# A change to a kernel

A Trainium2 kernel in Tile for eight cores. Each change is traced through the code before it is run; then its result is given, and at the end why.

## The inputs

From the reference program:

~~~python
kernel_name = 'mk_flamingo_gated_d1_seqx_r8_fe298c'
~~~

The reference program's inputs, by name, type and shape, before any split over the cores:

~~~text
x: bfloat16 [32, 56, 256]
ctx_2048: bfloat16 [32, 1500, 256]
g_xattn: bfloat16 [1]
g_ffn: bfloat16 [1]
L0_xattn_Wq: bfloat16 [256, 256]
L0_xattn_Wk: bfloat16 [256, 256]
L0_xattn_Wv: bfloat16 [256, 256]
L0_ffn_W_gate: bfloat16 [16, 256]
L0_ffn_W_qkv: bfloat16 [768, 256]
~~~

## The kernel

This version passes the check below.

~~~python
import concourse.bass as bass
import concourse.tile as tile
from concourse import mybir
BF = mybir.dt.bfloat16
F32 = mybir.dt.float32
U32 = mybir.dt.uint32
ACTF = mybir.ActivationFunctionType
ALU = mybir.AluOpType
AX = mybir.AxisListType
ENG = mybir.EngineType
NB = 4
NT = 56
D = 256
CT = 125
NCH = 12
NC = NB * NCH
GROUPS = [(4 * i, 4) for i in range(12)]
NG = len(GROUPS)
LOC = {}
for _g, (_a, _n) in enumerate(GROUPS):
    for _k in range(_n):
        LOC[_a + _k] = (_g, _k)
SC8 = 8 ** -0.5
SUM_LO, SUM_HI = 2.0 ** -60, 2.0 ** 60
GS = 18
def input_shard_spec():
    ax = ("core_a", "core_b", "hbm")
    return {"x": (ax, None, None), "ctx_2048": (ax, None, None)}
def kernel(tc, ins, outs):
    with tc.manual_schedule(engines={ENG.PE, ENG.Activation, ENG.DVE, ENG.Pool}):
        body(tc, ins, outs)
def body(tc, ins, outs):
    nc = tc.nc
    x, ctx = ins["x"], ins["ctx_2048"]
    out = outs[0]
    Wq, Wk, Wv = ins["L0_xattn_Wq"], ins["L0_xattn_Wk"], ins["L0_xattn_Wv"]
    Wg, Wqkv = ins["L0_ffn_W_gate"], ins["L0_ffn_W_qkv"]
    with (
        tc.sbuf_pool(name="const", bufs=1) as cp,
        tc.sbuf_pool(name="work", bufs=2) as wp,
        tc.psum_pool(name="ps_s", bufs=3) as psS,
        tc.psum_pool(name="ps_x", bufs=1) as psX,
        tc.psum_pool(name="ps_y", bufs=1) as psY,
    ):
        nc.scalar.preload_act_table_set("natural_log_exp_and_others")
        ident = cp.tile([128, 128], BF, name="ident")
        nc.gpsimd.memset(ident[:], 1.0)
        nc.gpsimd.affine_select(out=ident[:], in_=ident[:], pattern=[[-1, 128]], compare_op=ALU.is_equal,
                                fill=0.0, base=0, channel_multiplier=1)
        ctT = [cp.tile([128, 2, 512], BF, name=f"ctT{G}") for G in range(NG)]
        xx = cp.tile([128, 2, D], BF, name="xx")
        xt = [xx[:, p] for p in range(2)]
        w_r = cp.tile([128, 2, 2, D], BF, name="w_r")
        wq_n = cp.tile([128, 2, D], BF, name="wq_n")
        wkvT = cp.tile([128, 2, 4, 128], BF, name="wkvT")
        wqT = cp.tile([128, 2, 2, 128], BF, name="wqT")
        w2T = cp.tile([128, 2, 6, 128], BF, name="w2T")
        wgT = cp.tile([128, 2, 16], BF, name="wgT")
        gx = cp.tile([128, 2], BF, name="gx")
        nc.vector.memset(xx[:], 0.0)
        warm = cp.tile([128, 512], BF, name="warm")
        nc.vector.memset(warm[:], 0.0)
        x_v = x[:].rearrange("(p b) n d -> b n p d", b=2)
        ctx_f = ctx[:].rearrange("b n d -> (b n) d")
        c_s = [500 * G // 16 * 16 for G in range(NG)]
        def load_ctx(G):
            nc.sync.dma_start_transpose(out=ctT[G][:], in_=ctx_f[c_s[G]:c_s[G] + 512])
        nc.scalar.dma_start(out=xx[0:NT], in_=x_v[0])
        nc.scalar.dma_start(out=xx[64:64 + NT], in_=x_v[1])
        nc.scalar.dma_start(out=wq_n[:], in_=Wq[:].rearrange("(h i) c -> i h c", i=128))
        load_ctx(0)
        nc.sync.dma_start_transpose(out=w_r[:, 0], in_=Wk[:])
        nc.sync.dma_start_transpose(out=w_r[:, 1], in_=Wv[:])
        nc.gpsimd.dma_start(out=gx[:, 0:1], in_=ins["g_xattn"][:].unsqueeze(0).to_broadcast([128, 1]))
        nc.gpsimd.dma_start(out=gx[:, 1:2], in_=ins["g_ffn"][:].unsqueeze(0).to_broadcast([128, 1]))
        for G in range(1, NG):
            load_ctx(G)
        nc.sync.dma_start_transpose(out=w2T[:].rearrange("p c k n -> p c (k n)"), in_=Wqkv[:])
        nc.sync.dma_start_transpose(out=wgT[:], in_=Wg[:])
        eps6 = cp.tile([128, 1], F32, name="eps6")
        nc.vector.memset(eps6[:], 1e-6)
        eps5 = cp.tile([128, 1], F32, name="eps5")
        nc.vector.memset(eps5[:], 1e-5)
        bm4 = cp.tile([128, 2, 2], BF, name="bm4")
        bm16 = cp.tile([128, 8], BF, name="bm16")
        with nc.allow_low_precision(reason="exact 0/1 masks"):
            nc.vector.tensor_reduce(bm4[:], ident[:].rearrange("p (j g d i) -> p g i j d", j=4, g=2, i=2), AX.XY, ALU.add)
            nc.vector.tensor_reduce(bm16[:], ident[:].rearrange("p (a d) -> p a d", a=8), AX.X, ALU.add)
        kT = [cp.tile([128, 2, n, 128], BF, name=f"kT{g}") for g, (_, n) in enumerate(GROUPS)]
        kv = [cp.tile([CT, n, 32, GS], BF, name=f"kv{g}") for g, (_, n) in enumerate(GROUPS)]
        for g in range(NG):
            nc.vector.memset(kv[g][:, :, 16:32, 16:17], 1.0)
        NP = 5
        P = [cp.tile([128, 32, 64], BF, name=f"P{i}") for i in range(NP)]
        for t in P:
            nc.gpsimd.memset(t[:, :, NT:64], 0.0)
        for g in range(NG):
            nc.gpsimd.memset(kT[g][:, :, :, CT:128], 0.0)
        bm4f = cp.tile([128, 4, NT], BF, name="bm4f")
        nc.gpsimd.tensor_copy(bm4f[:], bm4[:].rearrange("p g i -> p (g i)").unsqueeze(2).to_broadcast([128, 4, NT]))
        bm16f = cp.tile([128, 8, NT], BF, name="bm16f")
        nc.gpsimd.tensor_copy(bm16f[:], bm16[:].unsqueeze(2).to_broadcast([128, 8, NT]))
        qbd = [cp.tile([128, 2, 4, NT], BF, name=f"qbd{b}") for b in range(NB)]
        att = [cp.tile([128, 32, 8], F32, name=f"att{p}") for p in range(2)]
        for p in range(2):
            nc.gpsimd.memset(att[p][:], 0.0)
        acc = [cp.tile([128, 16, 17], F32, name=f"acc{b}") for b in range(NB)]
        def S_(shape, dt, nm):
            return psS.tile(shape, dt, name=nm, tag="s")
        def X(shape, dt, nm):
            return psX.tile(shape, dt, name=nm, tag="x")
        def Y(shape, dt, nm):
            return psY.tile(shape, dt, name=nm, tag="y")
        def warm_up(ps, n):
            for _ in range(n):
                nc.tensor.matmul(ps[:], ident[:], warm[:], start=True, stop=True, skip_group_check=True)
        wps = Y([128, 512], F32, "warm")
        warm_up(wps, 6)
        def rsqrt_(dst, src, scale, epst, n, tag):
            t = wp.tile([128, n], F32, name="rs" + tag)
            p = src.shape[0]
            nc.scalar.activation(t[0:p], src, ACTF.Ln, bias=epst[0:p], scale=scale)
            nc.scalar.activation(dst, t[0:p], ACTF.Exp, scale=-0.5)
        def qpath(p, alloc, evac):
            st = wp.tile([128, 6], F32, name="stq")
            mv = wp.tile([128, 2], F32, name="mvq")
            nc.vector.bn_stats(st[:], xt[p])
            nc.vector.bn_aggr(mv[:], st[:])
            yield
            rstd = wp.tile([128, 1], F32, name="rstdq")
            rsqrt_(rstd[:], mv[:, 1:2], 1.0, eps5, 1, "lnq")
            if p == 1:
                yield
            h = wp.tile([128, D], BF, name="hq")
            nc.vector.tensor_scalar(h[:], xt[p], mv[:, 0:1], rstd[:], ALU.subtract, ALU.mult)
            yield
            ps = alloc([128, 2, 128], BF, "hT")
            for c in range(2):
                nc.tensor.transpose(ps[:, c, :], h[:, 128 * c:128 * c + 128], ident[:])
            hT = wp.tile([128, 2, 128], BF, name="hTq")
            evac(hT[:], ps[:])
            yield
            ps = alloc([128, 2, 8, 8, 2], F32, "qps")
            for c in range(2):
                nc.tensor.matmul(ps[:], hT[:, c, :], wqT[:, :, c], start=(c == 0), stop=(c == 1))
            q = wp.tile([128, 16, 8, 2], F32, name="q_f", bufs=1)
            sq = wp.tile([128, 16, 8, 2], F32, name="q_sq", bufs=1)
            pq = ps[:].rearrange("p h g d i -> p (h g) d i")
            if p == 0:
                nc.scalar.activation(sq[:], pq, ACTF.Square)
                nc.vector.tensor_copy(q[:], pq)
            else:
                nc.vector.tensor_copy(q[:], pq)
                nc.gpsimd.tensor_tensor(sq[:], q[:], q[:], ALU.mult)
                yield
            ss = wp.tile([128, 16, 2], F32, name="q_ss")
            nc.vector.tensor_reduce(ss[:], sq[:].rearrange("p g d i -> p g i d"), AX.X, ALU.add)
            yield
            r = wp.tile([128, 16, 2], F32, name="q_r")
            rsqrt_(r[:].rearrange("p g i -> p (g i)"), ss[:].rearrange("p g i -> p (g i)"), 0.125, eps6, 32, "q")
            yield
            qh = wp.tile([128, 16, 8, 2], BF, name="q_h")
            (nc.vector if p == 0 else nc.gpsimd).tensor_tensor(
                qh[:], q[:], r[:].unsqueeze(2).to_broadcast([128, 16, 8, 2]), ALU.mult)
            yield
            pt = alloc([128, 2, 128], BF, "qT")
            qf = qh[:].rearrange("p g d i -> p (g d i)")
            for c in range(2):
                nc.tensor.transpose(pt[:, c, :], qf[:, 128 * c:128 * c + 128], ident[:])
            qT = wp.tile([128, 2, 128], BF, name="qT_sb")
            evac(qT[:], pt[:])
            for b2 in range(2):
                b = 2 * p + b2
                for c in range(2):
                    nc.vector.tensor_tensor(
                        qbd[b][:, c], qT[:, c, 64 * b2:64 * b2 + NT].unsqueeze(1).to_broadcast([128, 4, NT]),
                        bm4f[:], ALU.mult)
                if b == 0:
                    yield
            yield
        rss, kns = {}, {}
        def ctk(u, c):
            G, k = LOC[u]
            o = 500 * G - c_s[G] + CT * k
            return ctT[G][:, c, o:o + CT]
        def kv_out(u):
            G, k = LOC[u]
            if G not in rss:
                rss[G] = wp.tile([CT, GROUPS[G][1], 16, 2], F32, name="kss", bufs=3)
            return G, k
        def st_KV(u, alloc=None, mode="pool"):
            G, k = kv_out(u)
            ps = (alloc or X)([128, 32, 16], F32, "kvp")
            for c in range(2):
                nc.tensor.matmul(ps[0:CT], ctk(u, c), wkvT[:, c], start=(c == 0), stop=(c == 1))
            kk = kv[G][:, k, 0:16, 0:16]
            sq = wp.tile([CT, 16, 8, 2], F32, name="ksq", bufs=2)
            if mode == "act":
                nc.scalar.activation(sq[:].rearrange("p g d i -> p g (d i)"), ps[0:CT, 0:16], ACTF.Square)
                nc.vector.tensor_copy(kk, ps[0:CT, 0:16])
                nc.vector.tensor_reduce(rss[G][:, k], sq[:].rearrange("p g d i -> p g i d"), AX.X, ALU.add)
                return lambda: nc.scalar.copy(kv[G][:, k, 16:32, 0:16], ps[0:CT, 16:32])
            if mode.startswith("evac"):
                nc.scalar.copy(kv[G][:, k, :, 0:16], ps[0:CT])
            else:
                nc.vector.tensor_copy(kv[G][:, k, :, 0:16], ps[0:CT])
            nc.gpsimd.tensor_tensor(sq[:].rearrange("p g d i -> p g (d i)"), kk, kk, ALU.mult)
            if mode.endswith("last"):
                return lambda: nc.vector.tensor_reduce(rss[G][:, k], sq[:].rearrange("p g d i -> p g i d"),
                                                       AX.X, ALU.add)
            t1 = wp.tile([CT, 16, 4, 2], F32, name="kt1", bufs=2)
            nc.gpsimd.tensor_tensor(t1[:], sq[:, :, 0:4], sq[:, :, 4:8], ALU.add)
            t2 = wp.tile([CT, 16, 2, 2], F32, name="kt2", bufs=2)
            nc.gpsimd.tensor_tensor(t2[:], t1[:, :, 0:2], t1[:, :, 2:4], ALU.add)
            nc.gpsimd.tensor_tensor(rss[G][:, k], t2[:, :, 0], t2[:, :, 1], ALU.add)
        def st_KV2(u, mode):
            G, k = kv_out(u)
            ps = S_([128, 2, 512], F32, "kvp2")
            for e in range(2):
                for c in range(2):
                    nc.tensor.matmul(ps[0:CT, e], ctk(u + e, c), wkvT[:, c], start=(c == 0), stop=(c == 1))
            sq = wp.tile([CT, 2, 16, 8, 2], F32, name="ksq2", bufs=2)
            pv = ps[0:CT].rearrange("p e (g d) -> p e g d", d=16)
            dst = kv[G][:, k:k + 2, :, 0:16]
            if mode == "act":
                nc.scalar.activation(sq[:].rearrange("p e g d i -> p e (g d i)"), ps[0:CT, :, 0:256], ACTF.Square)
            def evac():
                if u == 2:
                    nc.vector.tensor_copy(kv[G][:, k:k + 2, 0:16, 0:16], pv[:, :, 0:16])
                    nc.scalar.copy(kv[G][:, k:k + 2, 16:32, 0:16], pv[:, :, 16:32])
                else:
                    nc.scalar.copy(dst, pv)
                if mode == "pool":
                    kk = kv[G][:, k:k + 2, 0:16, 0:16]
                    nc.gpsimd.tensor_tensor(sq[:].rearrange("p e g d i -> p e g (d i)"), kk, kk, ALU.mult)
            def red():
                nc.vector.tensor_reduce(
                    rss[G][:, k:k + 2].rearrange("p e g i -> p (e g) i"), sq[:].rearrange("p e g d i -> p (e g) i d"),
                    AX.X, ALU.add)
            return evac, red
        rts = {}
        lns = {}
        def st_LN(G):
            n = GROUPS[G][1]
            lns[G] = wp.tile([CT, n * 32], F32, name="rsk")
            nc.scalar.activation(lns[G][:], rss[G][:].rearrange("p k g i -> p (k g i)"), ACTF.Ln, bias=eps6[0:CT],
                                 scale=0.125)
        def st_EX(G):
            rts[G] = wp.tile([CT, GROUPS[G][1], 16, 2], BF, name="kr_r", bufs=3)
            nc.scalar.activation(rts[G][:].rearrange("p k g i -> p (k g i)"), lns[G][:], ACTF.Exp, scale=-0.5)
        def st_LE(G):
            st_LN(G)
            st_EX(G)
        def st_mul(G):
            n = GROUPS[G][1]
            kn = wp.tile([CT, n, 16, 8, 2], BF, name="kn", bufs=2)
            kns[G] = kn
            for k in range(n):
                nc.vector.tensor_tensor(
                    kn[:, k], kv[G][:, k, 0:16, 0:16].rearrange("p g (d i) -> p g d i", i=2),
                    rts[G][:, k].unsqueeze(2).to_broadcast([CT, 16, 8, 2]), ALU.mult)
        def st_kT(G, alloc=None, evac=None):
            c0, n = GROUPS[G]
            ps = (alloc or Y)([128, 2, n, 128], BF, "kTp")
            for k in range(n):
                kf = kns[G][:, k].rearrange("p g d i -> p (g d i)")
                for h in range(2):
                    nc.tensor.transpose(ps[:, h, k, 0:CT], kf[:, 128 * h:128 * h + 128], ident[0:CT, 0:CT])
            (evac or nc.vector.tensor_copy)(kT[G][:, :, :, 0:CT], ps[:, :, :, 0:CT])
        pairs = {}
        def st_S(c):
            b = c // NCH
            pr = [psS.tile([128, 2, 512], F32, name="s", tag="s") for _ in range(2)]
            pairs[c] = pr
            for h in range(2):
                for j in range(4):
                    sl = slice(32 * j, 32 * j + 32)
                    nc.tensor.matmul(pr[j // 2][:, j % 2, 224 * h:224 * h + 224], kT[LOC[c][0]][sl, h, LOC[c][1]],
                                     qbd[b][sl, h].rearrange("p a n -> p (a n)"), start=(h == 0), stop=True,
                                     skip_group_check=True)
        def st_E(c, t):
            Pt = P[c % NP]
            nc.scalar.activation(
                Pt[:, 16 * t:16 * t + 16, 0:NT].rearrange("p (j s) n -> p j s n", j=2),
                pairs[c][t][:, :, 0:448].rearrange("p j (s n) -> p j s n", n=NT), ACTF.Exp, scale=SC8)
        def st_PV(c, n=2, alloc=None):
            b = c // NCH
            ps = (alloc or Y)([128, 16, 17], F32, "pv")
            first = True
            for cc in range(c, c + n):
                Pt = P[cc % NP]
                for j in range(4):
                    for h in range(2):
                        for g2 in range(2):
                            sidx = (j * 2 + h) * 2 + g2
                            gp = 8 * h + 2 * j + g2
                            nc.tensor.matmul(ps[:, gp], Pt[0:CT, 2 * sidx:2 * sidx + 2].rearrange("p a n -> p (a n)"),
                                             kv[LOC[cc][0]][:, LOC[cc][1], 16 + gp, 0:17], start=first,
                                             stop=(cc == c + n - 1),
                                             skip_group_check=True)
                            first = False
            if c % NCH == 0:
                nc.vector.tensor_copy(acc[b][:], ps[:])
            else:
                nc.vector.tensor_tensor(acc[b][:], ps[:], acc[b][:], ALU.add)
        def finish(b):
            p, b2 = b // 2, b % 2
            rec = wp.tile([128, 16], F32, name="rec")
            nc.vector.reciprocal(rec[:], acc[b][:, :, 16])
            av = att[p][:].rearrange("p (g two) d -> p g two d", two=2)
            for o in range(2):
                nc.vector.tensor_tensor(
                    av[64 * b2:64 * b2 + NT, :, o, :], acc[b][64 * o:64 * o + NT, :, 8 * o:8 * o + 8],
                    rec[64 * o:64 * o + NT].unsqueeze(2).to_broadcast([NT, 16, 8]), ALU.mult)
        tg = cp.tile([128, 2], F32, name="tg")
        cmask = cp.tile([128, 8, NT], BF, name="cmask")
        iota16 = cp.tile([128, 16], F32, name="iota16")
        ebuf = cp.tile([128, 16, 64], BF, name="ebuf")
        vbd = [cp.tile([128, 2, 17], BF, name=f"vbd{b2}") for b2 in range(2)]
        def gates():
            gs = cp.tile([128, 2], F32, name="gs")
            nc.gpsimd.tensor_scalar(gs[:], gx[:], 0.0, 2.0, ALU.is_ge, ALU.mult)
            nc.gpsimd.tensor_scalar(gs[:], gs[:], -1.0, None, ALU.add)
            ga = cp.tile([128, 2], F32, name="ga")
            nc.gpsimd.tensor_tensor(ga[:], gx[:], gs[:], ALU.mult)
            yield
            ge = cp.tile([128, 2], F32, name="ge")
            nc.scalar.activation(ge[:], ga[:], ACTF.Exp, scale=-2.0)
            gl = cp.tile([128, 2], F32, name="gl")
            nc.scalar.activation(gl[:], ge[:], ACTF.Ln, bias=1.0)
            gd = cp.tile([128, 2], F32, name="gd")
            nc.scalar.activation(gd[:], gl[:], ACTF.Exp, scale=-1.0)
            yield
            gn = cp.tile([128, 2], F32, name="gn")
            nc.gpsimd.tensor_scalar(gn[:], ge[:], -1.0, 1.0, ALU.mult, ALU.add)
            nc.gpsimd.tensor_tensor(gn[:], gn[:], gs[:], ALU.mult)
            nc.gpsimd.tensor_tensor(tg[:], gn[:], gd[:], ALU.mult)
            yield
        def ffn_memsets():
            nc.gpsimd.memset(cmask[:], 0.0)
            for b2 in range(2):
                sl = slice(64 * b2, 64 * b2 + 64)
                nc.gpsimd.affine_select(out=cmask[sl], in_=cmask[sl], pattern=[[0, 8], [-1, NT]],
                                        compare_op=ALU.is_ge, fill=-1e30, base=0, channel_multiplier=1)
            nc.gpsimd.iota(iota16[:], pattern=[[1, 16]], base=0, channel_multiplier=0,
                           allow_small_or_imprecise_dtypes=True)
            nc.gpsimd.memset(ebuf[:], 0.0)
            nc.gpsimd.memset(rmask[:], 0.0)
            for b2 in range(2):
                nc.gpsimd.memset(rmask[64 * b2:64 * b2 + NT], 1.0)
                nc.gpsimd.memset(vbd[b2][:], 0.0)
                for o in range(2):
                    nc.gpsimd.memset(vbd[b2][64 * o:64 * o + 64, o, 16:17], 1.0)
        def ffn(p, res):
            x1 = wp.tile([128, D], F32, name="x1")
            nc.vector.scalar_tensor_tensor(x1[:], att[p][:].rearrange("p h d -> p (h d)"), tg[:, 0:1], xt[p],
                                           ALU.mult, ALU.add)
            st = wp.tile([128, 6], F32, name="stf")
            mv = wp.tile([128, 2], F32, name="mvf")
            nc.vector.bn_stats(st[:], x1[:])
            nc.vector.bn_aggr(mv[:], st[:])
            yield
            rstd = wp.tile([128, 1], F32, name="rstdf")
            rsqrt_(rstd[:], mv[:, 1:2], 1.0, eps5, 1, "lnf")
            yield
            hb = wp.tile([128, D], BF, name="hf")
            nc.vector.tensor_scalar(hb[:], x1[:], mv[:, 0:1], rstd[:], ALU.subtract, ALU.mult)
            yield
            ps = X([128, 2, 128], BF, "hT")
            for c in range(2):
                nc.tensor.transpose(ps[:, c, :], hb[:, 128 * c:128 * c + 128], ident[:])
            hT = wp.tile([128, 2, 128], BF, name="hTf")
            nc.vector.tensor_copy(hT[:], ps[:])
            yield
            tail = p == 1
            AX_, AY_ = (S_, S_) if tail else (X, Y)
            if tail:
                pg = X([128, 16], F32, "pgate")
                pq = Y([128, 2, 128], F32, "pqT")
            pkv = AX_([128, 2, 16, 16], F32, "pkv")
            if tail:
                pas = [S_([128, 448], F32, "pa") for _ in range(2)]
            def mm_gate():
                for c in range(2):
                    nc.tensor.matmul(pg[:], hT[:, c], wgT[:, c], start=(c == 0), stop=(c == 1), skip_group_check=True)
            def mm_q():
                for h in range(2):
                    for c in range(2):
                        nc.tensor.matmul(pq[:, h], w2T[:, c, h], hT[:, c], start=(c == 0), stop=(c == 1),
                                         skip_group_check=True)
            def mm_kv(k0, k1):
                for c in range(2):
                    nc.tensor.matmul(pkv[:, k0:k1], hT[:, c], w2T[:, c, 2 + 2 * k0:2 + 2 * k1], start=(c == 0 and k0 == 0),
                                     stop=(c == 1), skip_group_check=True)
            def mm_mask(h):
                nc.tensor.matmul(pas[h][:], ident[:], cmask[:], start=True, stop=False, skip_group_check=True)
            if tail:
                mm_gate()
                mm_kv(0, 1)
                mm_q()
                mm_kv(1, 2)
                mm_mask(0)
                mm_mask(1)
            else:
                mm_kv(0, 2)
                yield
                pgq = Y([128, 272], F32, "pgq")
                pg, pq = pgq[:, 256:272], pgq[:, 0:256].rearrange("p (h n) -> p h n", h=2)
                mm_gate()
                mm_q()
            lg = wp.tile([128, 16], F32, name="lg")
            nc.vector.tensor_copy(lg[:], pg[:])
            mx = wp.tile([128, 8], F32, name="mx")
            nc.vector.max(mx[:], lg[:])
            mi = wp.tile([128, 8], U32, name="mi")
            nc.vector.max_index(mi[:], mx[:], lg[:])
            nmx = wp.tile([128, 1], F32, name="nmx")
            nc.vector.tensor_scalar(nmx[:], mx[:, 0:1], -1.0, None, ALU.mult)
            mif = wp.tile([128, 1], F32, name="mif")
            nc.vector.tensor_copy(mif[:], mi[:, 0:1])
            qTf = wp.tile([128, 2, 128], BF, name="qTf")
            if p == 0:
                nc.vector.tensor_copy(qTf[:], pq[:])
            else:
                nc.scalar.copy(qTf[:], pq[:])
            oh = wp.tile([128, 16], F32, name="oh")
            nc.vector.tensor_scalar(oh[:], iota16[:], mif[:], None, ALU.is_equal)
            tmp = wp.tile([128, 2, 16, 16], F32, name="ktmp", bufs=1)
            sel = wp.tile([128, 2, 16], F32, name="sel")
            def select(kq):
                nc.vector.tensor_tensor(tmp[:, kq], pkv[:, kq].rearrange("p h d -> p d h"),
                                        oh[:].unsqueeze(1).to_broadcast([128, 16, 16]), ALU.mult)
                nc.vector.tensor_reduce(sel[:, kq], tmp[:, kq], AX.X, ALU.add)
            select(0)
            krep = wp.tile([128, 8, 16], BF, name="krep")
            nc.vector.tensor_copy(krep[:], sel[:, 0:1, :].to_broadcast([128, 8, 16]))
            yield
            eg = wp.tile([128, 16], F32, name="eg")
            se = wp.tile([128, 1], F32, name="se")
            nc.scalar.activation(eg[:], lg[:], ACTF.Exp, bias=nmx[:], accum_out=se[:])
            yield
            pkT = Y([128, 128], BF, "pkT")
            nc.tensor.transpose(pkT[:], krep[:].rearrange("p a d -> p (a d)"), ident[:])
            kTs = wp.tile([128, 128], BF, name="kTs")
            nc.vector.tensor_copy(kTs[:], pkT[:])
            kbd = wp.tile([128, 2, 8, NT], BF, name="kbd", bufs=1)
            for b2 in range(2):
                nc.vector.tensor_tensor(
                    kbd[:, b2], kTs[:, 64 * b2:64 * b2 + NT].unsqueeze(1).to_broadcast([128, 8, NT]),
                    bm16f[:], ALU.mult)
            select(1)
            top1 = wp.tile([128, 1], F32, name="top1")
            nc.vector.reciprocal(top1[:], se[:])
            yield
            if not tail:
                pas = [alloc([128, 448], F32, "pa") for alloc in (X, Y)]
                mm_mask(0)
                mm_mask(1)
            for h in range(2):
                for b2 in range(2):
                    sl = slice(64 * b2, 64 * b2 + 64)
                    nc.tensor.matmul(pas[h][sl], qTf[:, h, sl], kbd[:, b2], start=False, stop=True,
                                     skip_group_check=True)
            for b2 in range(2):
                sl = slice(64 * b2, 64 * b2 + 64)
                for o in range(2):
                    nc.gpsimd.tensor_scalar(vbd[b2][64 * o:64 * o + 64, o, 0:16], sel[sl, 1], top1[sl], None, ALU.mult)
            am = wp.tile([128, 2, 8], F32, name="am")
            asb = wp.tile([128, 2, 8, NT], F32, name="asb", bufs=1)
            def soft(h):
                nc.scalar.activation(ebuf[:, 8 * h:8 * h + 8, 0:NT], asb[:, h], ACTF.Exp, scale=0.25)
            for h in range(2):
                pav = pas[h][:].rearrange("p (h k) -> p h k", k=NT)
                nc.vector.tensor_reduce(am[:, h], pav, AX.X, ALU.max)
                nc.vector.tensor_tensor(asb[:, h], pav, am[:, h].unsqueeze(2).to_broadcast([128, 8, NT]), ALU.subtract)
                if p == 1:
                    soft(h)
            yield
            if p == 0:
                soft(0)
                soft(1)
            yield
            ev = ebuf[:].rearrange("p (j two) k -> p j (two k)", two=2)
            eT = wp.tile([128, 8, 128], BF, name="eT", bufs=1)
            for h in range(2):
                if h == 0 or tail:
                    pe = (X, Y)[h]([128, 8, 128], BF, "pe")
                for j in range(4 * h, 4 * h + 4):
                    nc.tensor.transpose(pe[:, j], ev[:, j], ident[:])
                nc.vector.tensor_copy(eT[:, 4 * h:4 * h + 4], pe[:, 4 * h:4 * h + 4])
            yield
            py = (S_ if tail else Y)([128, 8, 34], F32, "py")
            for j in range(8):
                for b2 in range(2):
                    sl = slice(64 * b2, 64 * b2 + 64)
                    nc.tensor.matmul(py[sl, j], eT[:, j, sl], vbd[b2][:].rearrange("p o e -> p (o e)"),
                                     start=True, stop=True)
            pyv = py[:].rearrange("p j (o e) -> p (j o) e", o=2)
            ry = wp.tile([128, 16], F32, name="ry")
            nc.vector.reciprocal(ry[:], pyv[:, :, 16])
            yn = wp.tile([128, 16, 16], F32, name="yn")
            nc.vector.tensor_tensor(yn[:], pyv[:, :, 0:16], ry[:].unsqueeze(2).to_broadcast([128, 16, 16]), ALU.mult)
            xo = xos[:, p]
            nc.vector.scalar_tensor_tensor(xo, yn[:].rearrange("p h d -> p (h d)"), tg[:, 1:2], x1[:],
                                           ALU.mult, ALU.add)
            res[p] = xo
            yield
        oks = cp.tile([128, NB, 2, 16], BF, name="oks")
        rmask = cp.tile([128, 1], BF, name="rmask")
        cnt = cp.tile([1, 1], mybir.dt.int32, name="cnt")
        def check_rows(b):
            s = acc[b][:, :, 16]
            nc.gpsimd.tensor_scalar(oks[:, b, 0], s, SUM_LO, None, ALU.is_ge)
            nc.gpsimd.tensor_scalar(oks[:, b, 1], s, SUM_HI, None, ALU.is_le)
        def guard():
            ps = X([1, NB * 32], F32, "cnt")
            nc.tensor.matmul(ps[:], rmask[:], oks[:].rearrange("p b t g -> p (b t g)"), start=True, stop=True)
            nc.vector.tensor_reduce(cnt[:], ps[:], AX.X, ALU.min)
        def safe_attention():
            for b in range(NB):
                for gp in range(16):
                    h, j, g2 = gp // 8, (gp % 8) // 2, gp % 2
                    sl = slice(32 * j, 32 * j + 32)
                    lhs = qbd[b][sl, h, 2 * g2:2 * g2 + 2].rearrange("p a n -> p (a n)")
                    t = [S_([128, 2, 512], F32, "fs") for _ in range(2)]
                    for G in range(3):
                        nc.tensor.matmul(t[G // 2][0:2 * NT, G % 2], lhs,
                                         kT[3 * b + G][sl, h].rearrange("p k m -> p (k m)"), start=True, stop=True)
                    v = [t[i][0:2 * NT].rearrange("p e (k m) -> p e k m", m=128)[:, 0:2 - i, :, 0:CT] for i in range(2)]
                    mx = wp.tile([128, 3], F32, name="fmx")
                    nc.vector.tensor_reduce(mx[0:2 * NT, 0:1], v[0], AX.XYZ, ALU.max)
                    nc.vector.tensor_reduce(mx[0:2 * NT, 1:2], v[1], AX.XYZ, ALU.max)
                    nc.vector.tensor_tensor(mx[0:2 * NT, 2:3], mx[0:2 * NT, 0:1], mx[0:2 * NT, 1:2], ALU.max)
                    nm = wp.tile([128, 1], F32, name="fnm")
                    nc.vector.tensor_scalar(nm[0:2 * NT], mx[0:2 * NT, 2:3], -SC8, None, ALU.mult)
                    pf = wp.tile([128, 3, 4, CT], BF, name="fp", tag="asb", bufs=1)
                    for i in range(2):
                        nc.scalar.activation(pf[0:2 * NT, 2 * i:2 * i + 2 - i], v[i], ACTF.Exp, bias=nm[0:2 * NT],
                                             scale=SC8)
                    pt = P[gp % NP]
                    for i in range(2):
                        tr = (X, Y)[i]([128, 6, 2 * NT], BF, "ft")
                        for k in range(6):
                            kk = 6 * i + k
                            nc.tensor.transpose(tr[0:CT, k], pf[0:2 * NT, kk // 4, kk % 4], ident[0:2 * NT, 0:2 * NT])
                        nc.vector.tensor_copy(pt[0:CT, 12 * i:12 * i + 12, 0:NT],
                                              tr[0:CT].rearrange("p k (o n) -> p (k o) n", n=NT))
                    po = S_([128, 17], F32, "fo")
                    for kk in range(NCH):
                        nc.tensor.matmul(po[:], pt[0:CT, 2 * kk:2 * kk + 2].rearrange("p a n -> p (a n)"),
                                         kv[3 * b + kk // 4][:, kk % 4, 16 + gp, 0:17], start=(kk == 0),
                                         stop=(kk == NCH - 1))
                    nc.vector.tensor_copy(acc[b][:, gp], po[:])
                finish(b)
        xos = cp.tile([128, 2, D], BF, name="xos")
        every = cp.tile([128, 8, 2, D], BF, name="every")
        out_v = out[:].rearrange("(r q b) n f -> q b n r f", q=2, b=2)
        def send():
            with tc.collective(replica_groups=[list(range(8))], shared_outs=[every[:]], sems=1) as cc:
                (recv,) = cc.sems
                cc.remote_dma_broadcast_einops(every[:], xos[:], remote_sem=recv, repeat="R p q f -> S p R q f")
                cc.wait_inc(recv, 16, acquire=[every[:]])
            for b2 in range(2):
                for p in range(2):
                    (nc.sync, nc.scalar)[p].dma_start(out=out_v[p, b2], in_=every[64 * b2:64 * b2 + NT, :, p])
        vcopy, acopy = nc.vector.tensor_copy, nc.scalar.copy
        q0 = qpath(0, S_, acopy)
        q1 = qpath(1, Y, vcopy)
        ga = gates()
        ffn_memsets()
        next(q0)
        next(q0)
        ps = X([128, 2, 2, 128], BF, "wt")
        for h in range(2):
            for c in range(2):
                nc.tensor.transpose(ps[:, h, c], wq_n[:, h, 128 * c:128 * c + 128], ident[:])
        acopy(wqT[:].rearrange("p h c (g d i) -> p (h c g) d i", d=8, i=2),
              ps[:].rearrange("p h c (g i d) -> p (h c g) d i", i=2, d=8))
        next(q0)
        for c in range(2):
            for m in range(2):
                wv = w_r[:, m, c].rearrange("p (n two) -> p two n", two=2)
                vcopy(wkvT[:, c, m].rearrange("p (g d i) -> p g d i", d=8, i=2),
                      wv[:, 0].rearrange("p (g i d) -> p g d i", i=2, d=8))
                acopy(wkvT[:, c, 2 + m], wv[:, 1])
        next(q0)
        e0, r0 = st_KV2(0, "act")
        e0()
        r0()
        next(q0)
        next(q0)
        e2, r2 = st_KV2(2, "act")
        r2()
        e4, r4 = st_KV2(4, "pool")
        e4()
        e6, r6 = st_KV2(6, "pool")
        next(q0)
        st_LE(0)
        e2()
        st_mul(0)
        e6()
        st_kT(0, Y, vcopy)
        res = {}
        f0, f1 = ffn(0, res), ffn(1, res)
        pre, mid, post, act = {}, {}, {}, {}
        def at(d, t, f, *a):
            d.setdefault(t, []).append((f, a))
        for G in range(1, NG):
            A, n = GROUPS[G]
            if G > 1:
                for k in range(n):
                    at(mid, A - 8 + k, st_KV, A + k)
            at(post, max(A - 4, 1), st_LE, G)
            at(post, max(A - 3, 1), st_mul, G)
            at(pre, A - 2, st_kT, G)
        at(post, 6, lambda: next(q0))
        at(act, 3, lambda: next(ga))
        at(act, 4, lambda: next(ga))
        for d, t in ((post, 5), (act, 7), (post, 7), (pre, 8), (pre, 12), (post, 14), (act, 16), (post, 16), (pre, 20)):
            at(d, t, lambda: next(q1, None))
        at(act, 12, lambda: next(ga))
        for d, t in ((post, 26), (act, 28), (post, 28), (post, 30), (post, 41), (post, 42), (act, 44), (post, 44),
                     (post, 45), (act, 47), (post, 47)):
            at(d, t, lambda: next(f0))
        due = [r4, r6]
        for c in range(NC):
            st_S(c)
            for r in due:
                r()
            st_E(c, 0)
            for f, a in post.get(c, []):
                if f is st_LE and c > 1:
                    st_LN(*a)
            for f, a in act.get(c, []):
                f(*a)
            st_E(c, 1)
            for f, a in post.get(c, []):
                if f is st_LE:
                    if c <= 1:
                        st_LN(*a)
                    st_EX(*a)
            reds = []
            for f, a in mid.get(c, []):
                u = a[0]
                r = f(u, None, "last" if u % 4 == 3 or (u % 2 and u < 16) else "pool")
                if r:
                    reds.append(r)
            if c % 2 and c > 1:
                st_PV(c - 3, 2 if c < NC - 1 else 3)
                if c % NCH == 1:
                    finish((c - 13) // NCH)
                    check_rows((c - 13) // NCH)
            for f, a in pre.get(c, []):
                f(*a)
            due = reds
            for f, a in post.get(c, []):
                if f is not st_LE:
                    f(*a)
        st_PV(NC - 1, 1, S_)
        finish(NB - 1)
        check_rows(NB - 1)
        for _ in range(3):
            next(f1)
        for _ in f0:
            pass
        for _ in range(5):
            next(f1)
        guard()
        flag = nc.values_load(cnt[0:1, 0:1], min_val=0, max_val=2 * NT)
        for _ in f1:
            pass
        with tc.If(flag < 2 * NT, preferred_fallthrough_block=False):
            safe_attention()
            for p in range(2):
                for _ in ffn(p, res):
                    pass
        send()
~~~

## The check

Each version is built for the chip and then run in the instruction-level simulator with its race detector on. The run must end, and the outputs must be finite and agree with the reference within bounds. A version can fail by a data race, a semaphore race, a deadlock, NaN or inf, wrong values, a read of memory that it has not written, or a refusal by the build. The simulator fills memory that was never written with NaN and refuses most reads of bytes that still belong to an earlier tile. Tile gives a tile its slot at its first write; tiles of one tag take their slots in the order in which the code first writes them, while other ready work may be reordered; a deadlock over slots is found when the kernel is built.

## Change 1, to the kernel above

~~~diff
--- before.py
+++ after.py
@@ -115,7 +115,7 @@
             for _ in range(n):
                 nc.tensor.matmul(ps[:], ident[:], warm[:], start=True, stop=True, skip_group_check=True)
         wps = Y([128, 512], F32, "warm")
-        warm_up(wps, 6)
+        warm_up(wps, 8)
         def rsqrt_(dst, src, scale, epst, n, tag):
             t = wp.tile([128, n], F32, name="rs" + tag)
             p = src.shape[0]
@@ -213,31 +213,29 @@
             t2 = wp.tile([CT, 16, 2, 2], F32, name="kt2", bufs=2)
             nc.gpsimd.tensor_tensor(t2[:], t1[:, :, 0:2], t1[:, :, 2:4], ALU.add)
             nc.gpsimd.tensor_tensor(rss[G][:, k], t2[:, :, 0], t2[:, :, 1], ALU.add)
-        def st_KV2(u, mode):
+        def st_KV2(u):
             G, k = kv_out(u)
             ps = S_([128, 2, 512], F32, "kvp2")
             for e in range(2):
                 for c in range(2):
                     nc.tensor.matmul(ps[0:CT, e], ctk(u + e, c), wkvT[:, c], start=(c == 0), stop=(c == 1))
             sq = wp.tile([CT, 2, 16, 8, 2], F32, name="ksq2", bufs=2)
+            sqf = sq[:].rearrange("p e g d i -> p e g (d i)")
             pv = ps[0:CT].rearrange("p e (g d) -> p e g d", d=16)
             dst = kv[G][:, k:k + 2, :, 0:16]
-            if mode == "act":
-                nc.scalar.activation(sq[:].rearrange("p e g d i -> p e (g d i)"), ps[0:CT, :, 0:256], ACTF.Square)
-            def evac():
-                if u == 2:
-                    nc.vector.tensor_copy(kv[G][:, k:k + 2, 0:16, 0:16], pv[:, :, 0:16])
-                    nc.scalar.copy(kv[G][:, k:k + 2, 16:32, 0:16], pv[:, :, 16:32])
-                else:
-                    nc.scalar.copy(dst, pv)
-                if mode == "pool":
-                    kk = kv[G][:, k:k + 2, 0:16, 0:16]
-                    nc.gpsimd.tensor_tensor(sq[:].rearrange("p e g d i -> p e g (d i)"), kk, kk, ALU.mult)
+            def square():
+                nc.scalar.activation(sqf, pv[:, :, 0:16], ACTF.Square)
+            def square_pool():
+                nc.gpsimd.tensor_tensor(sqf, dst[:, :, 0:16], dst[:, :, 0:16], ALU.mult)
             def red():
                 nc.vector.tensor_reduce(
                     rss[G][:, k:k + 2].rearrange("p e g i -> p (e g) i"), sq[:].rearrange("p e g d i -> p (e g) i d"),
                     AX.X, ALU.add)
-            return evac, red
+            def keys(eng):
+                eng(dst[:, :, 0:16], pv[:, :, 0:16])
+            def vals(eng):
+                eng(dst[:, :, 16:32], pv[:, :, 16:32])
+            return square, square_pool, red, keys, vals
         rts = {}
         lns = {}
         def st_LN(G):
@@ -564,7 +562,7 @@
                 for p in range(2):
                     (nc.sync, nc.scalar)[p].dma_start(out=out_v[p, b2], in_=every[64 * b2:64 * b2 + NT, :, p])
         vcopy, acopy = nc.vector.tensor_copy, nc.scalar.copy
-        q0 = qpath(0, S_, acopy)
+        q0 = qpath(0, lambda s, d, n: (Y if n == "qT" else S_)(s, d, n), acopy)
         q1 = qpath(1, Y, vcopy)
         ga = gates()
         ffn_memsets()
@@ -577,29 +575,35 @@
         acopy(wqT[:].rearrange("p h c (g d i) -> p (h c g) d i", d=8, i=2),
               ps[:].rearrange("p h c (g i d) -> p (h c g) d i", i=2, d=8))
         next(q0)
+        warm_up(wps, 1)
         for c in range(2):
             for m in range(2):
                 wv = w_r[:, m, c].rearrange("p (n two) -> p two n", two=2)
                 vcopy(wkvT[:, c, m].rearrange("p (g d i) -> p g d i", d=8, i=2),
                       wv[:, 0].rearrange("p (g i d) -> p g d i", i=2, d=8))
-                acopy(wkvT[:, c, 2 + m], wv[:, 1])
+                (vcopy, acopy)[c](wkvT[:, c, 2 + m], wv[:, 1])
         next(q0)
-        e0, r0 = st_KV2(0, "act")
-        e0()
+        sq0, _, r0, k0, v0 = st_KV2(0)
+        sq0()
         r0()
         next(q0)
         next(q0)
-        e2, r2 = st_KV2(2, "act")
+        sq2, _, r2, k2, v2 = st_KV2(2)
+        sq2()
+        k0(acopy)
         r2()
-        e4, r4 = st_KV2(4, "pool")
-        e4()
-        e6, r6 = st_KV2(6, "pool")
+        k2(vcopy)
+        _, sq4, r4, k4, v4 = st_KV2(4)
+        st_LE(0)
         next(q0)
-        st_LE(0)
-        e2()
+        v0(acopy)
         st_mul(0)
-        e6()
+        v2(acopy)
+        k4(acopy)
+        v4(acopy)
+        sq4()
         st_kT(0, Y, vcopy)
+        r6 = st_KV(6, X, "last")
         res = {}
         f0, f1 = ffn(0, res), ffn(1, res)
         pre, mid, post, act = {}, {}, {}, {}
@@ -609,10 +613,11 @@
             A, n = GROUPS[G]
             if G > 1:
                 for k in range(n):
-                    at(mid, A - 8 + k, st_KV, A + k)
-            at(post, max(A - 4, 1), st_LE, G)
-            at(post, max(A - 3, 1), st_mul, G)
+                    at(mid, A - 7 + k, st_KV, A + k)
+            at(post, A - 3, st_LE, G)
+            at(post, A - 3, st_mul, G)
             at(pre, A - 2, st_kT, G)
+        at(mid, 0, st_KV, 7)
         at(post, 6, lambda: next(q0))
         at(act, 3, lambda: next(ga))
         at(act, 4, lambda: next(ga))
~~~

### Trace

1. Diff in order.
 - Warm-up goes from 6 to 8 matmuls into `wps` (tag "y", one bank).
 - `st_KV2` loses `mode` and returns `square, square_pool, red, keys, vals`, touching tag "s", `ksq2` (bufs=2), `kv` and `rss`.
 - `q0` allocates its "qT" tile from Y, the rest from S_.
 - One more warm matmul into `wps` comes after the third `next(q0)`.
 - The last `wkvT` copies alternate between VectorE and ScalarE.
 - The prologue is reordered; unit 6 goes through `st_KV(6, X, "last")`, unit 7 through `mid[0]`.
 - `mid` moves from A-8+k to A-7+k; `st_LE` and `st_mul` both move to A-3.

2. Can the late `warm_up(wps, 1)` write a bank already handed on? Tag "y" has one slot. Before that line, the Y-allocating calls are only `wps = Y(...)`: `q0`'s second call computes `h`, the third allocates "hT", which the lambda sends to S_, and "wt" is `X`. `q1` has not started. The next Y tile is "qT" in the seventh `next(q0)`, after the extra matmul in code. So `wps` still owns the bank, and all its accessors precede "qT". Each warm matmul is start=True from `ident` and `warm`, both filled earlier, and nothing reads the result.

3. Count `next(q0)`: 2, then 1 (hT), 1 (qps, ss), 2 (r, qh), 1 (qT, qbd[0]) makes 7. The eighth is still `at(post, 6, ...)` and makes `qbd[1]`. `qbd[0]` exists before `st_S(0)`. The lambda takes three positional arguments, as in `alloc([128, 2, 128], BF, "qT")`.

4. Slots of tag "s" (three of two banks; with X and Y, 8 banks). First writes: hT→0, qps→1, kvp2(0)→2, kvp2(2)→0, kvp2(4)→1, then `st_S(0)` two, `st_S(1)` two.
 - kvp2(2) needs hT released: its reader `evac(hT...)` is in the third call.
 - kvp2(4) needs qps: read by `sq` and `q` in the fourth call.
 - `st_S(0)` takes the slots of kvp2(0) and kvp2(2): accessors `sq0`, `k0`, `v0` and `sq2`, `k2`, `v2`, all written before the loop.
 - `st_S(1)` takes kvp2(4), read by `k4` and `v4`, and `pairs[0][0]`, read by `st_E(0, 0)`.
 Is there an accessor behind the write that waits for it, which would close a cycle on the manually ordered engines? None: every reader precedes the waiting writer in code, so every wait points backwards.

5. Bytes of group 0. Keys of units 0–1 by `k0(acopy)`, 2–3 by `k2(vcopy)`, values by `v0` and `v2`; column 16 of rows 16:32 by the earlier memset. `rss[0][:,0:2]` comes from `r0`, `[:,2:4]` from `r2`. `st_LE(0)` follows both, `st_mul(0)` follows `k0`, `k2` and `st_LE(0)`, and `st_kT(0, Y, vcopy)` follows the mul. The "qT" tile's `evac` precedes that Y tile. Complete.

6. Group 1. `k4` and `v4` fill `kv[1][:,0:2]`, then `sq4` squares the keys from SBUF. Does Pool touch PSUM? `square_pool` uses `dst`, a view of `kv`, and `sqf`, so no. `ksq2` has two slots: sq0, sq2, then sq4 waits for sq0, whose reader `r0` is earlier. Unit 6 in X: the previous X tile "wt" was evacuated by `acopy`. With mode "last", neither test matches "act" nor "evac", so VectorE copies, Pool squares, and a lambda comes back. `due = [r4, r6]` run at c=0 after `st_S(0)`. `mid[0]` gives `u=7`, `7 % 4 == 3`, "last", and its lambda runs at c=1.

7. At c=1, `post[1]` holds `st_LE(1)` and `st_mul(1)`. Is `rss[1]` complete there? r4 gives k=0,1, r6 k=2, and r7 k=3 is in `due` before `st_E(1, 0)`; the LN runs after `st_E(1, 1)` since `c <= 1`. The mul runs in the last post loop, `st_kT(1)` in `pre[2]`, and `st_S(4)` first reads `kT[1]`. In time.

8. Middle trip, G=2, A=8: units 8–11 at c=1..4. Unit 11's "last" reduction is due at c=5; `st_LN(2)` runs at c=5 after `due` and `st_E(5, 0)`, then `st_EX`, `st_mul(2)`, and `st_kT(2)` at c=6. G=11, A=44: units at 37..40, reduction 41, LN, EX and mul 41, kT 42, first used at 44. The one-step delay therefore still closes inside each group.

9. Rotating buffers under the new times. `ksq` bufs=2: sq8 at c=1 reuses sq6 (r6 at c=0); sq9 at c=2 reuses sq7 (r7 at c=1); sq11 at c=4 reuses sq9 (reduced at c=3). `kn` bufs=2: kn[2] at c=5 reuses kn[0], read by kT(0). `kss` bufs=3: rss[3] at c=5 reuses rss[0], read by LN(0). All readers lie earlier.

10. X is shared with `ffn(0)`. Could a later `st_KV` fall while `pkv` is live? `pkv` is X for p=0, first written at post 41, held until `select(1)` at post 44. The last `mid` is 40, and every `st_KV` evacuates X inside its call. The X use at post 30 also starts and ends in one stage. The shift by one leaves the last `st_KV` one step ahead of `pkv`. Y at 42: `pre` runs kT(11) with its evacuation, PV runs at odd c, and `pgq` starts in `post`; no Y tile is left with a later reader.

11. Shapes and banks. `pv[:, :, 0:16]` and `sqf` are both [125, 2, 16, 16]; `keys` and `vals` have the same form on both sides. Each matmul fills `ps[0:CT, e]`, 512 fp32, one bank, with start on c=0 for its own bank. ScalarE and VectorE both read kvp2(2): the Trainium skill says two engines in one bank × quadrant collide, reads included, and must be ordered. All of these name one tile, and Tile orders two engines on the same bank within a tensor. Separate tiles that are live at the same time lie in separate banks.

12. Numbers: squares for units 0–3 are from fp32 PSUM as before; for 4–7 from bf16 keys on Pool as before. Unit 6 and 7 copies merely move to VectorE. `wkvT` slots [c, 2+m] hold the same `wv[:, 1]`, whichever engine copies.

13. Weighing: no fault was found. The riskiest new access is the late `warm_up(wps, 1)` against Y's single bank, closed by the lambda's `(Y if n == "qT" else S_)`, which makes "qT" the next Y tile, after it. The second is `st_KV` of unit 47 at c=40 against `pkv` at post 41. The forecast is that the version should pass.

Verdict before the run: it passes the check (chance of passing: 92 in 100).

### Result

The version passed the check.

## Why change 1 passed

A near version deadlocked:

~~~text
concourse.bass_interp.DeadlockException: Deadlock detected!
Tile qT_354 (needed by I-355, InstMatmult from kernel.py::169) is waiting for a slot of tag 's' of pool 'ps_s' (bufs=3); all of that tag's slots are held by kvp2_319, kvp2_333, kvp2_344.
If the tiles on a line above must be live at the same time, raise bufs= for their tag or give some of them another tag.
Core 0, ins I-356, InstMatmult from kernel.py::169 deadlocked waiting for instruction I-355, InstMatmult from kernel.py::169 to start in instruction I-356
Core 0, ins I-358, InstTensorCopy from kernel.py::171 deadlocked waiting for instruction I-355, InstMatmult from kernel.py::169 to complete in instruction I-358
[cut]
~~~

From that version to this one:

~~~diff
--- before.py
+++ after.py
@@ -563,5 +563,5 @@
                     (nc.sync, nc.scalar)[p].dma_start(out=out_v[p, b2], in_=every[64 * b2:64 * b2 + NT, :, p])
         vcopy, acopy = nc.vector.tensor_copy, nc.scalar.copy
-        q0 = qpath(0, S_, acopy)
+        q0 = qpath(0, lambda s, d, n: (Y if n == "qT" else S_)(s, d, n), acopy)
         q1 = qpath(1, Y, vcopy)
         ga = gates()
~~~

The weak place is the seventh `next(q0)`, where qT is allocated. By then kvp2(0), kvp2(2) and kvp2(4) occupy all three slots of tag "s". The new order leaves `v0(acopy)`, the last reader of kvp2(0), until after that call.

The near version passed `S_` for everything, so qT asked for a fourth slot. Its message names exactly this: `qT_354` waits for tag 's', held by `kvp2_319`, `kvp2_333` and `kvp2_344`. Under the manual schedule ScalarE keeps code order. `evac(qT[:], pt[:])` is a ScalarE copy ahead of `v0(acopy)`, so qT waits for v0's release, v0 waits behind evac, and evac waits for qT's transposes. That reading of the cycle is likely; the printed message, cut, names only the waiting tile, the slot holders and the instructions behind I-355.

`(Y if n == "qT" else S_)` sends qT to tag "y". Its only earlier holder is `wps`, whose last access, `warm_up(wps, 1)`, comes before qT's transposes on TensorE, and no reader of `wps` exists. The deciding rule comes from the message and the code: a slot is freed only after its tile's last accessor, and where live tiles hold all of the tag's slots, at least one slot's last accessor must not sit on an in-order engine behind an instruction that needs the new tile.

The earlier kernel kept qT in `S_` safely because `e0()` and `e4()` had evacuated kvp2(0) and kvp2(4) before it.

On a chip. No chip run of this version is shown, and a pass in the simulator leaves that open.

The trace in hindsight. The forecast was right, but it missed the reason the lambda is there. Step 4 came nearest: its slot list is correct for this version, yet it never asks what is live when qT is written: three kvp2 tiles, with `v0`, `v2`, `k4` and `v4` still to come.

Step 13 is false in "closed by the lambda's". The extra warm matmul is safe through step 2's ordering alone; with qT in `S_` the next "y" tile would be kTp, later still. The lambda guards tag "s". Step 1 is false in "both move to A-3": `st_mul` stood at `max(A - 3, 1)`, which is A-3 for every group in that loop, so only `st_LE` moves, and only for G > 1.

The recounts hold: seven `next(q0)` calls, unit 47 at c=40 against `pkv` at post 41, eight PSUM banks. The pass settles the X and Y overlap doubts for the simulator.

To carry over. When a prologue change postpones the evacuation of a PSUM tile, count the live tiles of its tag at every later allocation, and where they hold all of that tag's slots, check that at least one slot's last reader does not sit on an in-order engine behind an instruction that needs the new tile.
